# A change to a kernel

A Trainium2 kernel in raw Bass. Each change is traced through the code before it is run; then its result is given, and at the end why.

## The inputs

From the reference program:

~~~python
kernel_name = 'mk_adaln_ffn_d1_seqx_r2_1dd338'
~~~

The reference program's inputs, by name, type and shape:

~~~text
x: float32 [4, 1024, 512]
cond_512: float32 [4, 256]
L0_cond_W: float32 [1536, 512]
L0_cond_b: float32 [512]
L0_ffn_w1: float32 [2048, 512]
L0_ffn_b1: float32 [2048]
L0_ffn_w2: float32 [512, 2048]
L0_ffn_b2: float32 [512]
~~~

## The kernel

This version passes the check below. Parts that the changes do not touch are left out, as marked.

~~~python
from contextlib import ExitStack
import concourse.bass as bass
from concourse import mybir
ALU = mybir.AluOpType
ACT = mybir.ActivationFunctionType
AX = mybir.AxisListType
F32 = mybir.dt.float32
F32R = mybir.dt.float32r
BF16 = mybir.dt.bfloat16
I32 = mybir.dt.int32
I16 = mybir.dt.int16
I8 = mybir.dt.int8
U8 = mybir.dt.uint8
P = 128
TB = 512
EPS = 1e-8
LOWEST = -3.0e38
INT_EDGE = 2.0 ** 31
BANKS = 8
def adaln_quantized_ffn(nc, x, cond, cond_w, cond_b, w1, b1, w2, b2, out):
    B, S, D = x.shape
    C = cond.shape[1]
    F = w1.shape[0]
    T = B * S
    NB = T // TB
    KD = D // P
    FT = F // P
    TJ = TB // P
    KC = 2 * KD
    CK = C // P
    SLOTS = NB // 2
    FQ = FT // 4
    WC = 4 * D
    HB = FT * TB
    assert S == 2 * TB and D == TB and F == WC and NB == 2 * B == 2 * KD and NB % 4 == 0
    x_blocks = x.rearrange("b s d -> (b s) d").rearrange("(n p j) d -> n p (j d)", p=P, j=TJ)
    out_blocks = out.rearrange("b s d -> (b s) d").rearrange("(n p j) d -> n p (j d)", p=P, j=TJ)
# ... lines 38 to 40 left out
    spill = nc.dram_tensor("hidden_spill", [SLOTS, P, HB], F32, kind="Internal").ap()
    with ExitStack() as ctx:
        def sb(name, shape, dt=F32, stack=ctx):
            return stack.enter_context(nc.sbuf_tensor(name, shape, dt))
        def sem(name):
            return ctx.enter_context(nc.semaphore(name))
        ident = sb("ident", [P, P])
        ident_bf = sb("ident_bf", [P, P], BF16)
        ones_row = sb("ones_row", [1, P])
# ... lines 50 to 54 left out
        raw_max = sb("raw_max", [P, NB * KD])
        bias1 = sb("bias1", [P, KD, B])
        bias1_inv = sb("bias1_inv", [P, KD, B])
        top1 = sb("top1", [P, B, KD])
        col = sb("col", [P, 1])
        peak = sb("peak", [1, 2])
        s_in = sb("s_in", [P, 1])
        s_in_inv = sb("s_in_inv", [P, 1])
        wmax = sb("wmax", [P, 2, 4])
# ... lines 64 to 72 left out
        htop = sb("htop", [P, FT])
        s_h = sb("s_h", [P, 1])
        s_h_inv = sb("s_h_inv", [P, 1])
        s_quant = sb("s_quant", [P, FT])
        s2_b = sb("s2_b", [P, D])
        b2_b = sb("b2_b", [P, D])
        steps = sb("steps", [P, 2, 4, TB], I16)
        w1_t = sb("w1_t", [P, KD, F], BF16)
        w2_t = sb("w2_t", [P, FT, D], BF16)
        pool_r = sb("pool_r", [P, NB * 1024])
        pool_q = sb("pool_q", [P, 2 * WC])
        with ExitStack() as first:
            x_in = sb("x_in", [P, 2, TJ, D], F32, first)
            x_hi = sb("x_hi", [P, 2, KD, TB], F32R, first)
            x_lo = sb("x_lo", [P, 2, KD, TB], F32R, first)
            cw_hi = sb("cw_hi", [P, KD, D], F32R, first)
            cw_lo = sb("cw_lo", [P, KD, D], F32R, first)
        hidden = sb("hidden", [P, SLOTS * HB])
        raw = hidden[:, 2 * HB:4 * HB]
        cw_in = pool_r[:, 0:KD * D].rearrange("p (k o) -> p k o", k=KD)
# ... lines 93 to 99 left out
        act_q = pool_r[:, :].bitcast(BF16)
        x_res = pool_r
        w_in = pool_q[:, :].rearrange("p (b c) -> p b c", b=2)
        hid_q = [w1_t[:, :, :].rearrange("p k f -> p (k f)").rearrange("p (f t) -> p f t", t=TB),
                 pool_q[:, :].bitcast(BF16).rearrange("p (f t) -> p f t", t=TB)]
        b2_tmp = steps[:, 1, 0:2, :].bitcast(F32).rearrange("p a b -> p (a b)")
        steps_u8 = steps[:, :, :, :].bitcast(U8).rearrange("p a b t -> p (a b t)")
        bank = [ctx.enter_context(nc.psum_tensor(f"bank{i}", [P, 512], F32)) for i in range(BANKS)]
        XT = bank[0:4]
        REL = bank[4:6]
        WT = [bank[6][:, :].bitcast(BF16), bank[7][:, :].bitcast(BF16)]
        x_landed = [sem("x_landed0"), sem("x_landed1")]
        cw_landed = [sem(f"cw_landed{k}") for k in range(KD)]
        rest_landed = sem("rest_landed")
        rows_landed = sem("rows_landed")
# ... lines 115 to 118 left out
        dve_step = sem("dve_step")
        cols_turned = sem("cols_turned")
        cols_ready = sem("cols_ready")
        cw_hi_ready = sem("cw_hi_ready")
        cw_lo_ready = sem("cw_lo_ready")
        x_turned = sem("x_turned")
        hi_ready = sem("hi_ready")
        lo_ready = sem("lo_ready")
        rel_done = sem("rel_done")
        rel_taken = sem("rel_taken")
# ... lines 129 to 136 left out
        top_ready = sem("top_ready")
        top_turned = sem("top_turned")
        peak_ready = sem("peak_ready")
        peak_spread = sem("peak_spread")
        s_in_ready = sem("s_in_ready")
        act_steps_ready = sem("act_steps_ready")
        act_q_ready = sem("act_q_ready")
        sw2_spread = sem("sw2_spread")
        sw2_copied = sem("sw2_copied")
        h_done = sem("h_done")
        h_taken = sem("h_taken")
        spilled = [sem("spilled0"), sem("spilled1")]
        reloaded = [sem("reloaded0"), sem("reloaded1")]
        xres_landed = [sem("xres_landed0"), sem("xres_landed1")]
        s_quant_ready = sem("s_quant_ready")
        steps_ready = sem("steps_ready")
        hid_ready = sem("hid_ready")
        y_done = sem("y_done")
        y_taken = sem("y_taken")
        sums_ready = sem("sums_ready")
        stored = [sem("stored0"), sem("stored1")]
        block = ctx.enter_context(nc.Block())
        @block.sync
        def _(sp):
            def load_x(n, par):
                sp.dma_start(x_in[:, par, :, :].rearrange("p j d -> p (j d)"),
                             x_blocks[bass.ds(n, 1), :, :].rearrange("a p c -> (a p) c")
                             ).then_inc(x_landed[par], 16)
            def load_w(chunks, n, par):
                dst = w_in[:, par, :]
                src = chunks[bass.ds(n, 1)]
                if chunks is w1_chunks:
                    dst = dst.rearrange("p (j d) -> p j d", j=4)
                    src = src.rearrange("a p j d -> (a p) j d")
                else:
                    src = src.rearrange("a p f -> (a p) f")
                sp.dma_start(dst, src).then_inc(w_landed[par], 16)
            for par in range(2):
                sp.sem_inc(spilled[par], 16)
                sp.sem_inc(reloaded[par], 16)
            load_x(0, 0)
            for k in range(KD):
                sp.dma_start(cw_in[:, k, :], cw_rows[:, k, :]).then_inc(cw_landed[k], 16)
            load_x(1, 1)
# ... lines 181 to 211 left out
            def reload(n, it, par):
                sp.wait_ge(reloaded[par], 16 + 16 * FQ * it)
                for q in range(FQ):
                    sp.wait_ge(hid_ready, 2 + FQ * n + q + 1)
                    sp.dma_start(
                        hidden[:, bass.ds(n * HB + q * 4 * TB, 4 * TB)],
                        spill[bass.ds(n, 1), :, q * 4 * TB:(q + 1) * 4 * TB].rearrange("a p c -> (a p) c")
                    ).then_inc(reloaded[par], 16)
            def store(n, slot, blk, par):
                sp.wait_ge(y_taken, 2 + n + 1)
                sp.dma_start(out_blocks[bass.ds(blk, 1), :, :].rearrange("a p c -> (a p) c"),
                             x_res[:, bass.ds(slot * WC, WC)]).then_inc(stored[par], 16)
# ... lines 224 to 234 left out
            for n in range(SLOTS - 1):
                store(n + SLOTS, n, n, n % 2)
            n = SLOTS - 1
            for j in range(TJ):
                sp.wait_ge(y_taken, 2 + NB - 1 + j + 1)
                sp.dma_start(out_blocks[n, :, j * D:(j + 1) * D],
                             x_res[:, n * WC + j * D:n * WC + (j + 1) * D]).then_inc(stored[1], 16)
            sp.wait_ge(stored[0], 16 * SLOTS)
            sp.wait_ge(stored[1], 16 * (SLOTS - 1 + TJ))
        @block.gpsimd
        def _(pool):
            pool.memset(ident[:, :], 0.0).then_inc(zeroed, 1)
            pool.memset(ident_bf[:, :], 0.0).then_inc(zeroed, 1)
            pool.wait_ge(zeroed, 2)
            for m in (ident, ident_bf):
                pool.affine_select(out=m[:, :], in_=m[:, :], compare_op=ALU.not_equal, fill=1.0, base=0,
                                   pattern=[[-1, P]], channel_multiplier=1).then_inc(ident_ready, 1)
            for k in range(KD):
                pool.wait_ge(cw_landed[k], 16)
                pool.tensor_copy(cw_hi[:, k, :], cw_in[:, k, :]).then_inc(cw_hi_ready, 1)
        @block.tensor
        def _(pe):
            pe.sem_inc(w_turned, 1)
            pe.wait_ge(ident_ready, 2)
            def turn_x(n, it, par, bank_used):
                pe.wait_ge(x_landed[par], 16 * (it + 1))
                for k in range(KD):
                    if bank_used:
                        pe.wait_ge(lo_ready, KD * (n - 1) + k + 1)
                    for j in range(TJ):
                        mm = pe.transpose(XT[k][:, j * P:(j + 1) * P], x_in[:, par, j, k * P:(k + 1) * P],
                                          ident[:, :])
                    mm.then_inc(x_turned, 1)
            def relation(n, par, ot):
                pe.wait_ge(rel_taken, KD * n + ot + 1)
                for k in range(KD):
                    if ot == 0:
                        pe.wait_ge(lo_ready, KD * n + k + 1)
                    for m, (w, v) in enumerate(((cw_hi, x_hi), (cw_hi, x_lo), (cw_lo, x_hi))):
                        mm = pe.matmul(REL[ot % 2][:, :], w[:, k, ot * P:(ot + 1) * P], v[:, par, k, :],
                                       start=(k == 0 and m == 0), stop=(k == KD - 1 and m == 2))
                mm.then_inc(rel_done, 1)
            def turn_w(n, half):
                if half == 0:
                    pe.wait_ge(w_bf_ready, 1 + n + 1)
                pe.wait_ge(w_taken, 1 + 2 * n + half)
                for t in range(8):
                    c = (8 * half + t) * P
                    mm = pe.transpose(WT[half][:, t * P:(t + 1) * P], w_bf[:, c:c + P], ident_bf[:, :])
                mm.then_inc(w_turned, 1)
            turn_x(0, 0, 0, False)
            pe.wait_ge(rows_landed, 48)
            turned = bank[7]
            for k in range(CK):
# ... lines 289 to 292 left out
            with pe.Fori(0, NB // 2 - 1) as it:
                for par in range(2):
                    n = 2 * it + par
                    turn_x(n + 1, it + par, 1 - par, True)
                    for ot in range(KD):
                        relation(n, par, ot)
                    for half in range(2):
                        turn_w(n, half)
            n = NB - 2
            turn_x(n + 1, NB // 2 - 1, 1, True)
            for ot in range(KD):
                relation(n, 0, ot)
            for half in range(2):
                turn_w(n, half)
# ... lines 307 to 313 left out
                                   start=(k == 0), stop=(k == KC - 1))
            mm.then_inc(bias_done, 1)
            n = NB - 1
            for ot in range(KD):
                relation(n, 1, ot)
            for half in range(2):
                turn_w(n, half)
            def spread_peak(count):
                pe.wait_ge(top_ready, count)
                pe.transpose(XT[0][0:1, 0:P], col[:, :], ident[:, :]).then_inc(top_turned, 1)
                pe.wait_ge(peak_ready, count)
                pe.matmul(XT[1][:, 0:1], ones_row[:, :], peak[:, 1:2], start=True, stop=True
                          ).then_inc(peak_spread, 1)
            pe.wait_ge(sw_ready, NB)
            pe.wait_ge(lo_ready, KD * NB)
            for k in range(KD):
                mm = pe.matmul(XT[2][:, k * P:(k + 1) * P], sw2[:, k:k + 1].to_broadcast([P, P]),
                               ident[:, :], start=True, stop=True)
            mm.then_inc(sw2_spread, 1)
            spread_peak(1)
            pe.wait_ge(w_taken, 2 + 2 * NB)
            pe.wait_ge(sw2_copied, 1)
            for rnd in range(2):
                with pe.Fori(0, SLOTS) as slot:
                    n = rnd * SLOTS + slot
                    pe.wait_ge(act_q_ready, 1 + n + 1)
                    for ft in range(FT):
                        pe.wait_ge(h_taken, FT * n + ft + 1)
                        for k in range(KD):
                            mm = pe.matmul(bank[ft % BANKS][:, :], w1_t[:, k, ft * P:(ft + 1) * P],
                                           act_q[:, bass.ds(n * (KD * TB) + k * TB, TB)],
                                           start=(k == 0), stop=(k == KD - 1))
                        mm.then_inc(h_done, 1)
            spread_peak(2)
            pe.sem_inc(y_done, 1)
            def product2(n, par, tiles):
                for ft in range(FT):
                    if ft % 4 == 0:
                        pe.wait_ge(hid_ready, 2 + FQ * n + ft // 4 + 1)
                    for j in tiles:
                        mm = pe.matmul(bank[TJ * par + j][:, :], hid_q[par][:, ft, j * P:(j + 1) * P],
                                       w2_t[:, ft, :], start=(ft == 0), stop=(ft == FT - 1))
                mm.then_inc(y_done, 1)
            with pe.Fori(0, NB // 2 - 1) as it:
                for par in range(2):
                    pe.wait_ge(y_taken, 2 * it + par + 1)
                    product2(2 * it + par, par, range(TJ))
            pe.wait_ge(y_taken, NB - 2 + 1)
            product2(NB - 2, 0, range(TJ))
            pe.wait_ge(y_taken, NB - 1 + 1)
            for j in range(TJ):
                product2(NB - 1, 1, [j])
        @block.scalar
        def _(act):
            def take_hi(n, par):
                for k in range(KD):
                    act.wait_ge(x_turned, KD * n + k + 1)
                    act.activation(x_hi[:, par, k, :], XT[k][:, :], ACT.Copy,
                                   accum_out=xsum[:, bass.ds(n * KD + k, 1)]).then_inc(hi_ready, 1)
            def quantize_w(n, par, w2_rows):
                act.wait_ge(winv_ready, n + 1)
                act.wait_ge(w_bf_ready, 1 + n)
                for j in range(4):
                    act.activation(w_steps[:, j * D:(j + 1) * D], w_in[:, par, j * D:(j + 1) * D], ACT.Copy,
                                   scale=winv[:, par, 0 if w2_rows else j:1 if w2_rows else j + 1]).then_inc(w_steps_ready, 1)
            def take_w1(n, half):
                act.wait_ge(w_turned, 1 + 2 * n + half + 1)
                for j in range(2):
                    ft = 4 * n + 2 * half + j
                    ins = act.activation(
                        w1_t[:, :, bass.ds(ft * P, P)],
                        WT[half][:, j * KD * P:(j + 1) * KD * P].rearrange("p (k f) -> p k f", k=KD), ACT.Copy)
                ins.then_inc(w_taken, 1)
            def take_w2(n, half):
                act.wait_ge(w_turned, 1 + 2 * n + half + 1)
                act.activation(w2_t[:, 8 * half:8 * half + 8, bass.ds((n - KD) * P, P)],
                               WT[half][:, :].rearrange("p (f d) -> p f d", f=8), ACT.Copy
                               ).then_inc(w_taken, 1)
            act.dma_start(cond_rows, cond.rearrange("b (k p) -> b k p", p=P)).then_inc(rows_landed, 16)
            act.dma_start(condb_rows, cond_b.rearrange("(k p) -> k p", p=P)).then_inc(rows_landed, 16)
            act.dma_start(b1_rows, b1.rearrange("(k p) -> k p", p=P)).then_inc(rows_landed, 16)
            act.sem_inc(w_taken, 2)
            act.sem_inc(act_q_ready, 1)
            act.sem_inc(act_steps_ready, SLOTS + 1)
            take_hi(0, 0)
            with act.Fori(0, KD // 2) as it:
                for par in range(2):
                    n = 2 * it + par
# ... lines 402 to 415 left out
            def quantize_act(n, b):
                act.wait_ge(act_q_ready, 1 + n)
                for k in range(KD):
                    ins = act.activation(act_steps[:, k * TB:(k + 1) * TB],
                                         raw[:, bass.ds((n * KD + k) * TB, TB)], ACT.Identity,
                                         scale=s_in_inv[:, 0:1], bias=bias1_inv[:, k, bass.ds(b, 1)])
                ins.then_inc(act_steps_ready, 1)
                act.wait_ge(act_steps_ready, SLOTS + 1 + n + 1)
                act.activation(act_q[:, bass.ds(n * (KD * TB), KD * TB)], act_steps, ACT.Copy
                               ).then_inc(act_q_ready, 1)
# ... lines 426 to 429 left out
            def quantize_hidden(n, slot, q):
                act.wait_ge(hid_ready, FQ * n + q + 1)
                for f in range(4):
                    ft = 4 * q + f
                    ins = act.activation(steps[:, q % 2, f, :], hidden[:, bass.ds(slot * HB + ft * TB, TB)],
                                         ACT.Copy, scale=s_quant[:, ft:ft + 1])
                ins.then_inc(steps_ready, 1)
# ... lines 437 to 452 left out
        def _(dve):
            done = [0]
            def step(ins):
                done[0] += 1
                ins.then_inc(dve_step, 1)
                dve.wait_ge(dve_step, done[0])
            def take_lo(n, par, chunks=range(KD)):
                for k in chunks:
                    dve.wait_ge(hi_ready, KD * n + k + 1)
                    dve.tensor_tensor(x_lo[:, par, k, :], XT[k][:, :], x_hi[:, par, k, :].bitcast(F32),
                                      ALU.subtract).then_inc(lo_ready, 1)
            def take_relation(n, ot):
                dve.wait_ge(rel_done, KD * n + ot + 1)
                dve.tensor_scalar(raw[:, bass.ds((n * KD + ot) * TB, TB)], REL[ot % 2][:, :], 1.0, None,
                                  ALU.mult, ALU.max, accum_out=raw_max[:, bass.ds(n * KD + ot, 1)]
                                  ).then_inc(rel_taken, 1)
            def scale_w(n, it, par, w2_rows):
                base = done[0] + 2 * n
                cols = 1 if w2_rows else 4
                dve.wait_ge(w_landed[par], 16 * (it + 1))
                dve.tensor_reduce(wmax[:, par, 0:cols], w_in[:, par, :].rearrange("p (j d) -> p j d", j=cols),
                                  AX.X, ALU.max, apply_absolute_value=True).then_inc(dve_step, 1)
                dve.wait_ge(dve_step, base + 1)
                dve.tensor_scalar(wmax[:, par, 0:cols], wmax[:, par, 0:cols], EPS, 1.0 / 127.0, ALU.max, ALU.mult
                                  ).then_inc(dve_step, 1)
                dve.wait_ge(dve_step, base + 2)
                dve.tensor_copy(sw2[:, bass.ds(n - KD, 1)] if w2_rows else sw1[:, bass.ds(4 * n, 4)],
                                wmax[:, par, 0:cols]).then_inc(sw_ready, 1)
                dve.reciprocal(winv[:, par, 0:cols], wmax[:, par, 0:cols]).then_inc(winv_ready, 1)
            def cast_w(n):
                dve.wait_ge(w_steps_ready, 4 * (n + 1))
                dve.wait_ge(w_turned, 1 + 2 * n)
                dve.tensor_copy(w_bf, w_steps).then_inc(w_bf_ready, 1)
            step(dve.memset(ones_row[:, :], 1.0))
            step(dve.memset(hmax[:, :], LOWEST))
            dve.sem_inc(rel_taken, 2)
            dve.sem_inc(w_bf_ready, 1)
            for k in range(KD):
                dve.wait_ge(cw_landed[k], 16)
                dve.wait_ge(cw_hi_ready, k + 1)
                dve.tensor_tensor(cw_lo[:, k, :], cw_in[:, k, :], cw_hi[:, k, :].bitcast(F32), ALU.subtract
                                  ).then_inc(cw_lo_ready, 1)
                take_lo(0, 0, [k])
            dve.wait_ge(cols_turned, 1)
            step(dve.tensor_copy(cond_t[:, :, :], bank[7][:, 0:CK * B].rearrange("p (k b) -> p k b", k=CK)))
            step(dve.tensor_copy(condb_col[:, :], bank[7][:, 64:64 + KD]))
            dve.tensor_copy(b1_col[:, :], bank[7][:, 128:128 + FT]).then_inc(cols_ready, 1)
            def phase1_block(n, it, par, w2_rows, last):
                if not last:
                    take_lo(n + 1, 1 - par)
                take_relation(n, 0)
                scale_w(n, it, par, w2_rows)
                take_relation(n, 1)
                take_relation(n, 2)
                cast_w(n)
                if last:
                    done[0] += 2 * NB
                    dve.wait_ge(bias_done, 1)
                    for k in range(KD):
                        ins = dve.tensor_scalar(bias1[:, k, :], XT[0][:, k * B:(k + 1) * B],
                                                condb_col[:, k:k + 1], None, ALU.add)
                    step(ins)
                take_relation(n, 3)
            with dve.Fori(0, KD // 2) as it:
                for par in range(2):
                    phase1_block(2 * it + par, it, par, False, False)
            for n in range(KD, NB - 1):
# ... lines 520 to 524 left out
            dve.tensor_scalar(mean_t[:, :, :], mean_t[:, :, :], 1.0 / S, None, ALU.mult
                              ).then_inc(mean_ready, 1)
            phase1_block(NB - 1, NB // 2 - 1, 1, True, True)
            by_batch = raw_max[:, :].rearrange("p (b h k) -> p h b k", h=2, k=KD)
            dve.wait_ge(rel_taken, 2 + NB * KD)
            step(dve.tensor_tensor(top1[:, :, :], by_batch[:, 0], by_batch[:, 1], ALU.max))
            step(dve.tensor_tensor(top1[:, :, :], top1[:, :, :], bias1[:, :, :].rearrange("p k b -> p b k"),
                                   ALU.add))
            def scale_of(tops, axis, count, scale, inverse):
                dve.tensor_reduce(col[:, :], tops, axis, ALU.max).then_inc(top_ready, 1)
                dve.wait_ge(top_turned, count)
                step(dve.tensor_reduce(peak[:, 0:1], XT[0][0:1, 0:P], AX.X, ALU.max))
                dve.tensor_scalar(peak[:, 1:2], peak[:, 0:1], EPS, 1.0 / 255.0, ALU.max, ALU.mult
                                  ).then_inc(peak_ready, 1)
                dve.wait_ge(peak_spread, count)
                step(dve.tensor_copy(scale[:, :], XT[1][:, 0:1]))
                step(dve.reciprocal(inverse[:, :], scale[:, :]))
            scale_of(top1[:, :, :], AX.XY, 1, s_in, s_in_inv)
            dve.tensor_scalar(bias1_inv[:, :, :], bias1[:, :, :], s_in_inv[:, 0:1], None, ALU.mult
                              ).then_inc(s_in_ready, 1)
            for k in range(KD):
                ins = dve.tensor_scalar(steps[:, 1, k, :], raw[:, k * TB:(k + 1) * TB], bias1[:, k, 0:1],
                                        s_in_inv[:, 0:1], ALU.add, ALU.mult)
            ins.then_inc(act_steps_ready, 1)
            dve.wait_ge(act_steps_ready, SLOTS + 1 + 1)
            dve.tensor_scalar(act_q[:, 0:KD * TB], steps[:, 1, :, :].rearrange("p k t -> p (k t)"), 0.0, 255.0,
                              ALU.max, ALU.min).then_inc(act_q_ready, 1)
            def rounded(value, as_int, kept):
                step(dve.tensor_copy(as_int, value))
                step(dve.tensor_scalar(kept, value, -INT_EDGE, INT_EDGE, ALU.max, ALU.min))
                step(dve.tensor_tensor(value, value, kept, ALU.subtract))
                step(dve.tensor_tensor(value, value, as_int, ALU.add))
# ... lines 557 to 561 left out
            def take_h(n, slot, spill_wait):
                if spill_wait is None:
                    dve.wait_ge(act_steps_ready, 1 + SLOTS * slot)
                else:
                    dve.wait_ge(*spill_wait)
                dve.wait_ge(h_taken, BANKS + FT * n)
                for ft in range(FT):
                    dve.wait_ge(h_done, FT * n + ft + 1)
                    dve.tensor_scalar(hidden[:, bass.ds(slot * HB + ft * TB, TB)], bank[ft % BANKS][:, :],
                                      qb1[:, ft:ft + 1], hmax[:, ft:ft + 1], ALU.add, ALU.max,
                                      accum_out=hmax[:, ft:ft + 1]).then_inc(h_taken, 1)
# ... lines 573 to 581 left out
                    take_h(SLOTS + slot, slot, (spilled[par], 16 + 16 * FQ * (it + 1)))
            dve.wait_ge(h_taken, BANKS + FT * NB)
            step(dve.tensor_tensor(htop[:, :], hmax[:, :], s1[:, :], ALU.mult))
            scale_of(htop[:, :], AX.X, 2, s_h, s_h_inv)
            dve.sem_inc(hid_ready, 2)
            dve.tensor_scalar(s_quant[:, :], s1[:, :], s_h_inv[:, 0:1], None, ALU.mult
                              ).then_inc(s_quant_ready, 1)
            dve.wait_ge(s_quant_ready, 1)
            def cast_hidden(n, q, par, first=False):
                dve.wait_ge(steps_ready, FQ * n + q + 1)
                if q == 0 and not first:
                    dve.wait_ge(y_done, n)
                dve.tensor_scalar(hid_q[par][:, 4 * q:4 * q + 4, :], steps[:, q % 2, :, :], 0.0, 255.0,
                                  ALU.max, ALU.min).then_inc(hid_ready, 1)
            def finish_last():
                n = NB - 1
                xs = [x_res[:, (SLOTS - 1) * WC + j * D:(SLOTS - 1) * WC + (j + 1) * D] for j in range(TJ)]
                dve.wait_ge(xres_landed[1], 16 * SLOTS)
                for j in range(TJ):
                    dve.tensor_tensor(xs[j], xs[j], b2_b[:, :], ALU.add).then_inc(sums_ready, 1)
                for j in range(TJ):
                    y = bank[TJ + j][:, :]
                    dve.wait_ge(y_done, n + 2 + j)
                    dve.tensor_tensor(y, y, s2_b[:, :], ALU.mult).then_inc(sums_ready, 1)
                    dve.wait_ge(sums_ready, 2 * TJ * n + TJ + j + 1)
                    dve.tensor_tensor(xs[j], xs[j], y, ALU.add).then_inc(y_taken, 1)
            def finish(n, par, slot, landed):
                xs = [x_res[:, bass.ds(slot * WC + j * D, D)] for j in range(TJ)]
                ys = [bank[TJ * par + j][:, :] for j in range(TJ)]
                dve.wait_ge(xres_landed[par], landed)
                for j in range(TJ):
                    dve.tensor_tensor(xs[j], xs[j], b2_b[:, :], ALU.add).then_inc(sums_ready, 1)
                dve.wait_ge(y_done, n + 2)
                for j in range(TJ):
                    dve.tensor_tensor(ys[j], ys[j], s2_b[:, :], ALU.mult).then_inc(sums_ready, 1)
                for j in range(TJ):
                    dve.wait_ge(sums_ready, 2 * TJ * n + TJ + j + 1)
                    ins = dve.tensor_tensor(xs[j], xs[j], ys[j], ALU.add)
                ins.then_inc(y_taken, 1)
            dve.sem_inc(y_taken, 1)
            for f in range(4):
                ins = dve.tensor_scalar(steps[:, 0, f, :], hidden[:, f * TB:(f + 1) * TB], s_quant[:, f:f + 1],
                                        None, ALU.mult)
            step(ins)
            cast_hidden(0, 0, 0, first=True)
            step(dve.tensor_scalar(s2_b[:, :], s2_b[:, :], s_h[:, 0:1], None, ALU.mult))
            step(dve.tensor_scalar(b2_b[:, :], b2_b[:, :], s_h_inv[:, 0:1], None, ALU.mult))
            cast_hidden(0, 1, 0, first=True)
            rounded(b2_b[:, :], bank[4][:, :].bitcast(I32), bank[5][:, :])
            cast_hidden(0, 2, 0, first=True)
            step(dve.tensor_tensor(b2_b[:, :], b2_b[:, :], s2_b[:, :], ALU.mult))
            dve.sem_inc(y_taken, 1)
            cast_hidden(0, 3, 0, first=True)
            with dve.Fori(0, SLOTS // 2) as it:
                for par in range(2):
                    n = 2 * it + par
# ... lines 638 to 647 left out
_INS = ['x', 'cond_512', 'L0_cond_W', 'L0_cond_b', 'L0_ffn_w1', 'L0_ffn_b1', 'L0_ffn_w2', 'L0_ffn_b2']
def kernel(**inputs):
# ... lines 650 to 655 left out
    for name in _INS:
        a = _np.ascontiguousarray(inputs[name])
        arrays[f"in_{name}_dram"] = a
        args.append(nc.dram_tensor(f"in_{name}_dram", a.shape, _mybir.dt.from_np(a.dtype), kind="ExternalInput").ap())
    shape = inputs['x'].shape
    args.append(nc.dram_tensor("out_dram", shape, _mybir.dt.float32, kind="ExternalOutput").ap())
# ... lines 662 to 665 left out
~~~

## The check

Each version is built for the chip and then run in the instruction-level simulator with its race detector on. The run must end, and the outputs must be finite and agree with the reference within bounds. A version can fail by a data race, a semaphore race, a deadlock, NaN or inf, wrong values, a read of memory that it has not written, or a refusal by the build. The simulator fills memory that was never written with NaN and refuses most reads of bytes that still belong to an earlier tile.

## Change 1, to the kernel above

~~~diff
--- before.py
+++ after.py
@@ -57,7 +57,7 @@
         bias1_inv = sb("bias1_inv", [P, KD, B])
         top1 = sb("top1", [P, B, KD])
         col = sb("col", [P, 1])
-        peak = sb("peak", [1, 2])
+        peak = sb("peak", [1, 1])
         s_in = sb("s_in", [P, 1])
         s_in_inv = sb("s_in_inv", [P, 1])
         wmax = sb("wmax", [P, 2, 4])
@@ -108,6 +108,7 @@
         XT = bank[0:4]
         REL = bank[4:6]
         WT = [bank[6][:, :].bitcast(BF16), bank[7][:, :].bitcast(BF16)]
+        x0_landed = sem("x0_landed")
         x_landed = [sem("x_landed0"), sem("x_landed1")]
         cw_landed = [sem(f"cw_landed{k}") for k in range(KD)]
         rest_landed = sem("rest_landed")
@@ -140,6 +141,7 @@
         peak_spread = sem("peak_spread")
         s_in_ready = sem("s_in_ready")
         act_steps_ready = sem("act_steps_ready")
+        first_act_ready = sem("first_act_ready")
         act_q_ready = sem("act_q_ready")
         sw2_spread = sem("sw2_spread")
         sw2_copied = sem("sw2_copied")
@@ -150,11 +152,14 @@
         xres_landed = [sem("xres_landed0"), sem("xres_landed1")]
         s_quant_ready = sem("s_quant_ready")
         steps_ready = sem("steps_ready")
+        first_hid_ready = sem("first_hid_ready")
         hid_ready = sem("hid_ready")
         y_done = sem("y_done")
         y_taken = sem("y_taken")
         sums_ready = sem("sums_ready")
         stored = [sem("stored0"), sem("stored1")]
+        last_pieces = [(j, bank[TJ + j], slice(0, D)) for j in range(TJ - 1)]
+        last_pieces += [(TJ - 1, bank[BANKS - 1], slice(0, D // 2)), (TJ - 1, bank[0], slice(D // 2, D))]
         block = ctx.enter_context(nc.Block())
         @block.sync
         def _(sp):
@@ -174,7 +179,10 @@
             for par in range(2):
                 sp.sem_inc(spilled[par], 16)
                 sp.sem_inc(reloaded[par], 16)
-            load_x(0, 0)
+            for h, landed in enumerate((x0_landed, x_landed[0])):
+                half = slice(h * TJ // 2, (h + 1) * TJ // 2)
+                sp.dma_start(x_in[:, 0, half, :].rearrange("p j d -> p (j d)"),
+                             x_blocks[0, :, half.start * D:half.stop * D]).then_inc(landed, 16)
             for k in range(KD):
                 sp.dma_start(cw_in[:, k, :], cw_rows[:, k, :]).then_inc(cw_landed[k], 16)
             load_x(1, 1)
@@ -235,12 +243,13 @@
             for n in range(SLOTS - 1):
                 store(n + SLOTS, n, n, n % 2)
             n = SLOTS - 1
-            for j in range(TJ):
-                sp.wait_ge(y_taken, 2 + NB - 1 + j + 1)
-                sp.dma_start(out_blocks[n, :, j * D:(j + 1) * D],
-                             x_res[:, n * WC + j * D:n * WC + (j + 1) * D]).then_inc(stored[1], 16)
+            for i, (j, _, cols) in enumerate(last_pieces):
+                sp.wait_ge(y_taken, 2 + NB - 1 + i + 1)
+                sp.dma_start(out_blocks[n, :, j * D + cols.start:j * D + cols.stop],
+                             x_res[:, n * WC + j * D + cols.start:n * WC + j * D + cols.stop]
+                             ).then_inc(stored[1], 16)
             sp.wait_ge(stored[0], 16 * SLOTS)
-            sp.wait_ge(stored[1], 16 * (SLOTS - 1 + TJ))
+            sp.wait_ge(stored[1], 16 * (SLOTS - 1 + len(last_pieces)))
         @block.gpsimd
         def _(pool):
             pool.memset(ident[:, :], 0.0).then_inc(zeroed, 1)
@@ -249,18 +258,14 @@
             for m in (ident, ident_bf):
                 pool.affine_select(out=m[:, :], in_=m[:, :], compare_op=ALU.not_equal, fill=1.0, base=0,
                                    pattern=[[-1, P]], channel_multiplier=1).then_inc(ident_ready, 1)
-            for k in range(KD):
-                pool.wait_ge(cw_landed[k], 16)
-                pool.tensor_copy(cw_hi[:, k, :], cw_in[:, k, :]).then_inc(cw_hi_ready, 1)
         @block.tensor
         def _(pe):
             pe.sem_inc(w_turned, 1)
             pe.wait_ge(ident_ready, 2)
-            def turn_x(n, it, par, bank_used):
+            def turn_x(n, it, par):
                 pe.wait_ge(x_landed[par], 16 * (it + 1))
                 for k in range(KD):
-                    if bank_used:
-                        pe.wait_ge(lo_ready, KD * (n - 1) + k + 1)
+                    pe.wait_ge(lo_ready, KD * (n - 1) + k + 1)
                     for j in range(TJ):
                         mm = pe.transpose(XT[k][:, j * P:(j + 1) * P], x_in[:, par, j, k * P:(k + 1) * P],
                                           ident[:, :])
@@ -270,6 +275,7 @@
                 for k in range(KD):
                     if ot == 0:
                         pe.wait_ge(lo_ready, KD * n + k + 1)
+                        pe.wait_ge(cw_lo_ready, k + 1)
                     for m, (w, v) in enumerate(((cw_hi, x_hi), (cw_hi, x_lo), (cw_lo, x_hi))):
                         mm = pe.matmul(REL[ot % 2][:, :], w[:, k, ot * P:(ot + 1) * P], v[:, par, k, :],
                                        start=(k == 0 and m == 0), stop=(k == KD - 1 and m == 2))
@@ -282,7 +288,14 @@
                     c = (8 * half + t) * P
                     mm = pe.transpose(WT[half][:, t * P:(t + 1) * P], w_bf[:, c:c + P], ident_bf[:, :])
                 mm.then_inc(w_turned, 1)
-            turn_x(0, 0, 0, False)
+            for h, landed in enumerate((x0_landed, x_landed[0])):
+                pe.wait_ge(landed, 16)
+                for k in range(KD):
+                    for j in range(h * TJ // 2, (h + 1) * TJ // 2):
+                        mm = pe.transpose(XT[k][:, j * P:(j + 1) * P], x_in[:, 0, j, k * P:(k + 1) * P],
+                                          ident[:, :])
+                    if h == 1:
+                        mm.then_inc(x_turned, 1)
             pe.wait_ge(rows_landed, 48)
             turned = bank[7]
             for k in range(CK):
@@ -293,14 +306,16 @@
             with pe.Fori(0, NB // 2 - 1) as it:
                 for par in range(2):
                     n = 2 * it + par
-                    turn_x(n + 1, it + par, 1 - par, True)
-                    for ot in range(KD):
+                    relation(n, par, 0)
+                    turn_x(n + 1, it + par, 1 - par)
+                    for ot in range(1, KD):
                         relation(n, par, ot)
                     for half in range(2):
                         turn_w(n, half)
             n = NB - 2
-            turn_x(n + 1, NB // 2 - 1, 1, True)
-            for ot in range(KD):
+            relation(n, 0, 0)
+            turn_x(n + 1, NB // 2 - 1, 1)
+            for ot in range(1, KD):
                 relation(n, 0, ot)
             for half in range(2):
                 turn_w(n, half)
@@ -314,59 +329,83 @@
                                    start=(k == 0), stop=(k == KC - 1))
             mm.then_inc(bias_done, 1)
             n = NB - 1
-            for ot in range(KD):
+            for ot in range(KD - 1):
                 relation(n, 1, ot)
             for half in range(2):
                 turn_w(n, half)
-            def spread_peak(count):
-                pe.wait_ge(top_ready, count)
-                pe.transpose(XT[0][0:1, 0:P], col[:, :], ident[:, :]).then_inc(top_turned, 1)
-                pe.wait_ge(peak_ready, count)
-                pe.matmul(XT[1][:, 0:1], ones_row[:, :], peak[:, 1:2], start=True, stop=True
-                          ).then_inc(peak_spread, 1)
             pe.wait_ge(sw_ready, NB)
             pe.wait_ge(lo_ready, KD * NB)
             for k in range(KD):
                 mm = pe.matmul(XT[2][:, k * P:(k + 1) * P], sw2[:, k:k + 1].to_broadcast([P, P]),
                                ident[:, :], start=True, stop=True)
             mm.then_inc(sw2_spread, 1)
+            relation(n, 1, KD - 1)
+            def spread_peak(count):
+                pe.wait_ge(top_ready, count)
+                pe.transpose(XT[0][0:1, 0:P], col[:, :], ident[:, :]).then_inc(top_turned, 1)
+                pe.wait_ge(peak_ready, count)
+                pe.matmul(XT[1][:, 0:1], ones_row[:, :], peak[:, :], start=True, stop=True
+                          ).then_inc(peak_spread, 1)
             spread_peak(1)
             pe.wait_ge(w_taken, 2 + 2 * NB)
             pe.wait_ge(sw2_copied, 1)
-            for rnd in range(2):
-                with pe.Fori(0, SLOTS) as slot:
-                    n = rnd * SLOTS + slot
+            def product1(n, ft):
+                pe.wait_ge(h_taken, FT * n + ft + 1)
+                for k in range(KD):
+                    mm = pe.matmul(bank[ft % BANKS][:, :], w1_t[:, k, ft * P:(ft + 1) * P],
+                                   act_q[:, bass.ds(n * (KD * TB) + k * TB, TB)],
+                                   start=(k == 0), stop=(k == KD - 1))
+                mm.then_inc(h_done, 1)
+            pe.wait_ge(h_taken, BANKS)
+            for k in range(KD):
+                pe.wait_ge(first_act_ready, k + 1)
+                for ft in range(BANKS):
+                    mm = pe.matmul(bank[ft][:, :], w1_t[:, k, ft * P:(ft + 1) * P], act_q[:, k * TB:(k + 1) * TB],
+                                   start=(k == 0), stop=(k == KD - 1))
+                    if k == KD - 1:
+                        mm.then_inc(h_done, 1)
+            for ft in range(BANKS, FT):
+                product1(0, ft)
+            for blocks in ((1, SLOTS), (SLOTS, NB)):
+                with pe.Fori(*blocks) as n:
                     pe.wait_ge(act_q_ready, 1 + n + 1)
                     for ft in range(FT):
-                        pe.wait_ge(h_taken, FT * n + ft + 1)
-                        for k in range(KD):
-                            mm = pe.matmul(bank[ft % BANKS][:, :], w1_t[:, k, ft * P:(ft + 1) * P],
-                                           act_q[:, bass.ds(n * (KD * TB) + k * TB, TB)],
-                                           start=(k == 0), stop=(k == KD - 1))
-                        mm.then_inc(h_done, 1)
+                        product1(n, ft)
             spread_peak(2)
             pe.sem_inc(y_done, 1)
-            def product2(n, par, tiles):
+            def product2(n, par, tiles, first=False):
                 for ft in range(FT):
-                    if ft % 4 == 0:
+                    if first and ft < 4:
+                        pe.wait_ge(first_hid_ready, ft + 1)
+                    elif ft % 4 == 0:
                         pe.wait_ge(hid_ready, 2 + FQ * n + ft // 4 + 1)
                     for j in tiles:
                         mm = pe.matmul(bank[TJ * par + j][:, :], hid_q[par][:, ft, j * P:(j + 1) * P],
                                        w2_t[:, ft, :], start=(ft == 0), stop=(ft == FT - 1))
                 mm.then_inc(y_done, 1)
-            with pe.Fori(0, NB // 2 - 1) as it:
+            for n in range(2):
+                pe.wait_ge(y_taken, n + 1)
+                product2(n, n, range(TJ), first=(n == 0))
+            with pe.Fori(1, NB // 2 - 1) as it:
                 for par in range(2):
                     pe.wait_ge(y_taken, 2 * it + par + 1)
                     product2(2 * it + par, par, range(TJ))
             pe.wait_ge(y_taken, NB - 2 + 1)
             product2(NB - 2, 0, range(TJ))
             pe.wait_ge(y_taken, NB - 1 + 1)
-            for j in range(TJ):
-                product2(NB - 1, 1, [j])
+            for i, (j, y_bank, cols) in enumerate(last_pieces):
+                if i == TJ:
+                    pe.wait_ge(y_taken, NB + 1)
+                for ft in range(FT):
+                    if i == 0 and ft % 4 == 0:
+                        pe.wait_ge(hid_ready, 2 + FQ * (NB - 1) + ft // 4 + 1)
+                    mm = pe.matmul(y_bank[:, cols], hid_q[1][:, ft, j * P:(j + 1) * P], w2_t[:, ft, cols],
+                                   start=(ft == 0), stop=(ft == FT - 1))
+                mm.then_inc(y_done, 1)
         @block.scalar
         def _(act):
-            def take_hi(n, par):
-                for k in range(KD):
+            def take_hi(n, par, chunks=range(KD)):
+                for k in chunks:
                     act.wait_ge(x_turned, KD * n + k + 1)
                     act.activation(x_hi[:, par, k, :], XT[k][:, :], ACT.Copy,
                                    accum_out=xsum[:, bass.ds(n * KD + k, 1)]).then_inc(hi_ready, 1)
@@ -393,9 +432,12 @@
             act.dma_start(condb_rows, cond_b.rearrange("(k p) -> k p", p=P)).then_inc(rows_landed, 16)
             act.dma_start(b1_rows, b1.rearrange("(k p) -> k p", p=P)).then_inc(rows_landed, 16)
             act.sem_inc(w_taken, 2)
-            act.sem_inc(act_q_ready, 1)
+            act.sem_inc(act_q_ready, 2)
             act.sem_inc(act_steps_ready, SLOTS + 1)
-            take_hi(0, 0)
+            for k in range(KD):
+                take_hi(0, 0, [k])
+                act.wait_ge(cw_landed[k], 16)
+                act.activation(cw_hi[:, k, :], cw_in[:, k, :], ACT.Copy).then_inc(cw_hi_ready, 1)
             with act.Fori(0, KD // 2) as it:
                 for par in range(2):
                     n = 2 * it + par
@@ -456,6 +498,10 @@
                 done[0] += 1
                 ins.then_inc(dve_step, 1)
                 dve.wait_ge(dve_step, done[0])
+            def mark(ins):
+                done[0] += 1
+                ins.then_inc(dve_step, 1)
+                return done[0]
             def take_lo(n, par, chunks=range(KD)):
                 for k in chunks:
                     dve.wait_ge(hi_ready, KD * n + k + 1)
@@ -485,23 +531,27 @@
                 dve.tensor_copy(w_bf, w_steps).then_inc(w_bf_ready, 1)
             step(dve.memset(ones_row[:, :], 1.0))
             step(dve.memset(hmax[:, :], LOWEST))
+            step(dve.memset(raw_max[:, :], LOWEST))
             dve.sem_inc(rel_taken, 2)
             dve.sem_inc(w_bf_ready, 1)
             for k in range(KD):
+                take_lo(0, 0, [k])
                 dve.wait_ge(cw_landed[k], 16)
                 dve.wait_ge(cw_hi_ready, k + 1)
                 dve.tensor_tensor(cw_lo[:, k, :], cw_in[:, k, :], cw_hi[:, k, :].bitcast(F32), ALU.subtract
                                   ).then_inc(cw_lo_ready, 1)
-                take_lo(0, 0, [k])
             dve.wait_ge(cols_turned, 1)
             step(dve.tensor_copy(cond_t[:, :, :], bank[7][:, 0:CK * B].rearrange("p (k b) -> p k b", k=CK)))
             step(dve.tensor_copy(condb_col[:, :], bank[7][:, 64:64 + KD]))
             dve.tensor_copy(b1_col[:, :], bank[7][:, 128:128 + FT]).then_inc(cols_ready, 1)
             def phase1_block(n, it, par, w2_rows, last):
-                if not last:
+                if last:
+                    scale_w(n, it, par, w2_rows)
+                    take_relation(n, 0)
+                else:
+                    take_relation(n, 0)
+                    scale_w(n, it, par, w2_rows)
                     take_lo(n + 1, 1 - par)
-                take_relation(n, 0)
-                scale_w(n, it, par, w2_rows)
                 take_relation(n, 1)
                 take_relation(n, 2)
                 cast_w(n)
@@ -512,7 +562,12 @@
                         ins = dve.tensor_scalar(bias1[:, k, :], XT[0][:, k * B:(k + 1) * B],
                                                 condb_col[:, k:k + 1], None, ALU.add)
                     step(ins)
+                    step(dve.tensor_tensor(top1[:, :, :], by_batch[:, 0], by_batch[:, 1], ALU.max))
+                    step(dve.tensor_tensor(top1[:, :, :], top1[:, :, :],
+                                           bias1[:, :, :].rearrange("p k b -> p b k"), ALU.add))
+                    step(dve.tensor_reduce(col[:, :], top1[:, :, :], AX.XY, ALU.max))
                 take_relation(n, 3)
+            by_batch = raw_max[:, :].rearrange("p (b h k) -> p h b k", h=2, k=KD)
             with dve.Fori(0, KD // 2) as it:
                 for par in range(2):
                     phase1_block(2 * it + par, it, par, False, False)
@@ -525,30 +580,36 @@
             dve.tensor_scalar(mean_t[:, :, :], mean_t[:, :, :], 1.0 / S, None, ALU.mult
                               ).then_inc(mean_ready, 1)
             phase1_block(NB - 1, NB // 2 - 1, 1, True, True)
-            by_batch = raw_max[:, :].rearrange("p (b h k) -> p h b k", h=2, k=KD)
-            dve.wait_ge(rel_taken, 2 + NB * KD)
-            step(dve.tensor_tensor(top1[:, :, :], by_batch[:, 0], by_batch[:, 1], ALU.max))
-            step(dve.tensor_tensor(top1[:, :, :], top1[:, :, :], bias1[:, :, :].rearrange("p k b -> p b k"),
-                                   ALU.add))
-            def scale_of(tops, axis, count, scale, inverse):
-                dve.tensor_reduce(col[:, :], tops, axis, ALU.max).then_inc(top_ready, 1)
+            def scale_of(count, scale, inverse):
                 dve.wait_ge(top_turned, count)
-                step(dve.tensor_reduce(peak[:, 0:1], XT[0][0:1, 0:P], AX.X, ALU.max))
-                dve.tensor_scalar(peak[:, 1:2], peak[:, 0:1], EPS, 1.0 / 255.0, ALU.max, ALU.mult
+                row = XT[0][0:1, 0:P]
+                dve.tensor_scalar(row, row, 1.0 / 255.0, EPS / 255.0, ALU.mult, ALU.max, accum_out=peak[:, :]
                                   ).then_inc(peak_ready, 1)
                 dve.wait_ge(peak_spread, count)
-                step(dve.tensor_copy(scale[:, :], XT[1][:, 0:1]))
-                step(dve.reciprocal(inverse[:, :], scale[:, :]))
-            scale_of(top1[:, :, :], AX.XY, 1, s_in, s_in_inv)
-            dve.tensor_scalar(bias1_inv[:, :, :], bias1[:, :, :], s_in_inv[:, 0:1], None, ALU.mult
-                              ).then_inc(s_in_ready, 1)
-            for k in range(KD):
-                ins = dve.tensor_scalar(steps[:, 1, k, :], raw[:, k * TB:(k + 1) * TB], bias1[:, k, 0:1],
-                                        s_in_inv[:, 0:1], ALU.add, ALU.mult)
-            ins.then_inc(act_steps_ready, 1)
-            dve.wait_ge(act_steps_ready, SLOTS + 1 + 1)
-            dve.tensor_scalar(act_q[:, 0:KD * TB], steps[:, 1, :, :].rearrange("p k t -> p (k t)"), 0.0, 255.0,
-                              ALU.max, ALU.min).then_inc(act_q_ready, 1)
+                inverted = mark(dve.reciprocal(inverse[:, :], XT[1][:, 0:1]))
+                copied = mark(dve.tensor_copy(scale[:, :], XT[1][:, 0:1]))
+                return inverted, copied
+            n = NB - 1
+            dve.wait_ge(rel_taken, 2 + NB * KD)
+            dve.tensor_scalar(col[:, :], raw_max[:, NB * KD - 1:NB * KD], bias1[:, KD - 1, B - 1:B], col[:, 0:1],
+                              ALU.add, ALU.max).then_inc(top_ready, 1)
+            inverted, copied = scale_of(1, s_in, s_in_inv)
+            dve.wait_ge(dve_step, inverted)
+            quantized = []
+            for k in range(KD + 1):
+                if k < KD:
+                    quantized.append(mark(dve.tensor_scalar(
+                        steps[:, 1, k, :], raw[:, k * TB:(k + 1) * TB], bias1[:, k, 0:1], s_in_inv[:, 0:1],
+                        ALU.add, ALU.mult)))
+                if k == 0:
+                    dve.tensor_scalar(bias1_inv[:, :, :], bias1[:, :, :], s_in_inv[:, 0:1], None, ALU.mult
+                                      ).then_inc(s_in_ready, 1)
+                if k > 0:
+                    dve.wait_ge(dve_step, quantized[k - 1])
+                    dve.tensor_scalar(act_q[:, (k - 1) * TB:k * TB], steps[:, 1, k - 1, :], 0.0, 255.0,
+                                      ALU.max, ALU.min).then_inc(first_act_ready, 1)
+            dve.sem_inc(act_steps_ready, 1)
+            dve.wait_ge(dve_step, copied)
             def rounded(value, as_int, kept):
                 step(dve.tensor_copy(as_int, value))
                 step(dve.tensor_scalar(kept, value, -INT_EDGE, INT_EDGE, ALU.max, ALU.min))
@@ -582,29 +643,32 @@
                     take_h(SLOTS + slot, slot, (spilled[par], 16 + 16 * FQ * (it + 1)))
             dve.wait_ge(h_taken, BANKS + FT * NB)
             step(dve.tensor_tensor(htop[:, :], hmax[:, :], s1[:, :], ALU.mult))
-            scale_of(htop[:, :], AX.X, 2, s_h, s_h_inv)
+            dve.tensor_reduce(col[:, :], htop[:, :], AX.X, ALU.max).then_inc(top_ready, 1)
+            inverted, copied = scale_of(2, s_h, s_h_inv)
             dve.sem_inc(hid_ready, 2)
+            dve.wait_ge(dve_step, inverted)
             dve.tensor_scalar(s_quant[:, :], s1[:, :], s_h_inv[:, 0:1], None, ALU.mult
                               ).then_inc(s_quant_ready, 1)
             dve.wait_ge(s_quant_ready, 1)
-            def cast_hidden(n, q, par, first=False):
+            def cast_hidden(n, q, par):
                 dve.wait_ge(steps_ready, FQ * n + q + 1)
-                if q == 0 and not first:
+                if q == 0:
                     dve.wait_ge(y_done, n)
                 dve.tensor_scalar(hid_q[par][:, 4 * q:4 * q + 4, :], steps[:, q % 2, :, :], 0.0, 255.0,
                                   ALU.max, ALU.min).then_inc(hid_ready, 1)
             def finish_last():
                 n = NB - 1
-                xs = [x_res[:, (SLOTS - 1) * WC + j * D:(SLOTS - 1) * WC + (j + 1) * D] for j in range(TJ)]
+                base = (SLOTS - 1) * WC
                 dve.wait_ge(xres_landed[1], 16 * SLOTS)
                 for j in range(TJ):
-                    dve.tensor_tensor(xs[j], xs[j], b2_b[:, :], ALU.add).then_inc(sums_ready, 1)
-                for j in range(TJ):
-                    y = bank[TJ + j][:, :]
-                    dve.wait_ge(y_done, n + 2 + j)
-                    dve.tensor_tensor(y, y, s2_b[:, :], ALU.mult).then_inc(sums_ready, 1)
-                    dve.wait_ge(sums_ready, 2 * TJ * n + TJ + j + 1)
-                    dve.tensor_tensor(xs[j], xs[j], y, ALU.add).then_inc(y_taken, 1)
+                    xs = x_res[:, base + j * D:base + (j + 1) * D]
+                    dve.tensor_tensor(xs, xs, b2_b[:, :], ALU.add).then_inc(sums_ready, 1)
+                for i, (j, y_bank, cols) in enumerate(last_pieces):
+                    y, xs = y_bank[:, cols], x_res[:, base + j * D + cols.start:base + j * D + cols.stop]
+                    dve.wait_ge(y_done, n + 2 + i)
+                    dve.tensor_tensor(y, y, s2_b[:, cols], ALU.mult).then_inc(sums_ready, 1)
+                    dve.wait_ge(sums_ready, 2 * TJ * n + TJ + i + 1)
+                    dve.tensor_tensor(xs, xs, y, ALU.add).then_inc(y_taken, 1)
             def finish(n, par, slot, landed):
                 xs = [x_res[:, bass.ds(slot * WC + j * D, D)] for j in range(TJ)]
                 ys = [bank[TJ * par + j][:, :] for j in range(TJ)]
@@ -619,19 +683,26 @@
                     ins = dve.tensor_tensor(xs[j], xs[j], ys[j], ALU.add)
                 ins.then_inc(y_taken, 1)
             dve.sem_inc(y_taken, 1)
-            for f in range(4):
-                ins = dve.tensor_scalar(steps[:, 0, f, :], hidden[:, f * TB:(f + 1) * TB], s_quant[:, f:f + 1],
-                                        None, ALU.mult)
-            step(ins)
-            cast_hidden(0, 0, 0, first=True)
+            quantized = []
+            for f in range(4 + 1):
+                if f < 4:
+                    quantized.append(mark(dve.tensor_scalar(
+                        steps[:, 0, f, :], hidden[:, f * TB:(f + 1) * TB], s_quant[:, f:f + 1], None, ALU.mult)))
+                if f > 0:
+                    dve.wait_ge(dve_step, quantized[f - 1])
+                    dve.tensor_scalar(hid_q[0][:, f - 1, :], steps[:, 0, f - 1, :], 0.0, 255.0,
+                                      ALU.max, ALU.min).then_inc(first_hid_ready, 1)
+            dve.wait_ge(first_hid_ready, 4)
+            dve.sem_inc(hid_ready, 1)
+            dve.wait_ge(dve_step, copied)
             step(dve.tensor_scalar(s2_b[:, :], s2_b[:, :], s_h[:, 0:1], None, ALU.mult))
             step(dve.tensor_scalar(b2_b[:, :], b2_b[:, :], s_h_inv[:, 0:1], None, ALU.mult))
-            cast_hidden(0, 1, 0, first=True)
+            cast_hidden(0, 1, 0)
             rounded(b2_b[:, :], bank[4][:, :].bitcast(I32), bank[5][:, :])
-            cast_hidden(0, 2, 0, first=True)
+            cast_hidden(0, 2, 0)
             step(dve.tensor_tensor(b2_b[:, :], b2_b[:, :], s2_b[:, :], ALU.mult))
             dve.sem_inc(y_taken, 1)
-            cast_hidden(0, 3, 0, first=True)
+            cast_hidden(0, 3, 0)
             with dve.Fori(0, SLOTS // 2) as it:
                 for par in range(2):
                     n = 2 * it + par
~~~

### Trace

1. Hunks in order.
 - `peak` shrinks to [1,1]. New semaphores: `x0_landed`, `first_act_ready`, `first_hid_ready`.
 - `last_pieces` has five entries, the last two being half-width on bank 7 and bank 0.
 - SP: the first x block is loaded in two halves; the last output block is stored in five pieces.
 - Pool: the `cw_hi` copies leave.
 - PE: first transposes by halves; `relation(n,·,0)` before `turn_x(n+1)`; `cw_lo_ready` wait; sw2 spread before the last relation; block 0 of product 1 with k outermost; products 2 of blocks 0 and 1 unrolled; last block by pieces.
 - ACT: makes `cw_hi`; `act_q_ready` starts at 2.
 - DVE: `mark`, memset of `raw_max`, reordered `phase1_block`, early `top1`/`col`, new `scale_of`, chunked first quantization of activations and hidden, `finish_last` by pieces.

2. Sizes follow from the assert and TJ: TB = D = 512, KD = 4, TJ = 4, NB = 8, B = 4, SLOTS = 4, FT = 16, FQ = 4. SBUF does not grow; three semaphores are added.

3. First load. Half 0 covers j = 0..1, x columns 0..1023, raising `x0_landed`; half 1 covers j = 2..3, raising `x_landed[0]` to 16. PE waits for each before its transposes, and `x_turned` rises only in half 1, after both halves of XT[k]. The later `x_landed[par]` wait of `16 * (it + 1)` still counts 16 for block 0.

4. Does anything read `cw_hi` or `cw_lo` early? ACT waits `cw_landed[k]`, writes with Copy into F32R (as it does for `x_hi`), and raises `cw_hi_ready`. DVE waits that, writes `cw_lo`, raises `cw_lo_ready`. DVE now runs `take_lo` first, so `lo_ready` no longer implies `cw_lo`; the added `pe.wait_ge(cw_lo_ready, k + 1)` replaces it and carries `cw_hi` transitively. No cycle: ACT needs only x_turned and DMA, DVE needs only ACT and DMA.

5. Phase 1 order. For n = 0: PE relation(0,0) needs rel_taken 1 (starts 2), then turn_x(1) waits `lo_ready` k+1, already met. DVE takes relation (0,0), scales, then waits hi_ready 5..8 from ACT after turn_x(1). relation(0,1) needs 2; relation(0,2) needs 3, met by the first take. Mid trip n = 3: relation(3,2) needs 15 = 2 + 13 takes, the thirteenth being (3,0). `x_hi[1-par]` is rewritten only after `x_turned` of n+1, which follows relation(n-1) on PE, where matmuls complete in program order. ACT's loop body is left out (lines 402-415); scale_w now precedes take_lo, so neither order of its quantize and take_hi can block on DVE.

6. Last block, n = 7. PE runs relations 0, 1, 2, turn_w, sw2 spread, relation 3. DVE: scale_w, takes 0..2, cast_w, which waits w_turned 15 from turn_w(6). turn_w(7) waits w_bf_ready 9, met by cast_w. The sw2 spread writes XT[2] after lo_ready 32. relation(7,3) needs rel_taken 32 = 2 + 30, the take of (7,1). No cycle. scale_w(7) uses `done[0] + 14`; `done[0] += 16` follows before the new `step` calls, so counts agree.

7. Early maximum: does `top1` read unwritten or stale `raw_max`? Column 31 holds LOWEST from the memset; columns 28..30 were written by earlier DVE instructions. DVE's queue is strict FIFO, and `step(ins)` after the bias adds waits for a later instruction's completion. Column 31 is n = 7, b = 3, h = 1, k = 3; it is added later with `bias1[:, KD - 1, B - 1:B]`, max with `col`, after `rel_taken` 34. The maximum is complete.

8. `scale_of`. In `take_h`, accum forms give op0 on the output and op1 as the reduction with scalar2 as seed. Here row/255 is reduced by max with EPS/255. If scalar2 were instead applied to each element, the maximum would be the same. The row in XT[0] is one PSUM input, fp32 output, legal on DVE. PE rewrites XT[0] only after `peak_ready` and later gates. `peak[:, :]` is [1,1], matching the one matmul column.

9. Is the XT[1] read of `tensor_copy(scale...)` exposed to PE? The first time, DVE waits `quantized[0]`, a later FIFO instruction, before the first `first_act_ready`. The second time, `s_quant_ready` is waited before `y_taken` rises. PE's write to bank 1 follows both. `s_in_inv` reads follow the `inverted` wait; `s_h` reads follow `copied`.

10. First activation block. DVE writes `steps[:, 1, k]`, waits its mark, writes chunk k, raises `first_act_ready`. PE waits h_taken 8, then per k runs eight banks with start at k = 0 and stop at k = 3, raising h_done 1..8 in order. ft 8 waits h_taken 9. The initial 8 comes from lines left out, but `take_h(0)` itself waits 8 before taking anything, so this cannot wait on itself.

11. `act_q_ready` starts at 2: can ACT's block 1 run too soon? It waits 2, may write `act_steps` while DVE still uses `steps[:, 1]`. The definition of `act_steps` is left out; DVE naming `steps[:, 1, ...]` separately suggests another half, though this is not shown. Its quantized write then waits act_steps_ready 7 = 5 + ACT 1 + DVE 1, needing both. After it, act_q_ready is 3, what PE waits for n = 1. A left-out SP wait on `act_q_ready`, or the use of `b2_tmp` in `steps[:, 1, 0:2]`, cannot be checked. take_h slots 2 and 3 wait 9 and 13 = 5 + 8 as before.

12. PE loops cover n = 1..3 and 4..7; h_done reaches 128 in the same order.

13. First hidden block. `hid_ready` is 2, then `sem_inc` after first_hid_ready 4 gives 3; PE's ft = 4 needs 4, from cast (0,1). ACT's q = 2 reuses `steps[:, 0]` at hid_ready 3, after all four DVE reads. `cast_hidden(0, 1..3)` never took the y_done branch, so dropping `first` alters nothing.

14. Product 2: n = 0, 1 unrolled, Fori 1..2 gives 2..5, then 6, 7. Bank 4 and 5 scratch of `rounded` ends before y_taken 2, waited by n = 1.

15. Last pieces. Piece 4 writes bank 0 after y_taken 9 = 2 + seven finishes, so block 6 has been read out. y_done for piece i is 9 + i, matching `n + 2 + i`. sums wait 60 + i + 1 matches 56 + 4 + i + 1. SP waits 10 + i. stored[1] totals 3 + 5 DMAs, as waited. DVE on bank 7 while PE writes bank 0 touches different banks. Columns 0:256 and 256:512 cover the last row group once.

16. No printed line fails. The riskiest new access is ACT's earlier start on `act_steps` with `act_q_ready` preset to 2; its write into `act_q` is closed by `act.wait_ge(act_steps_ready, SLOTS + 1 + n + 1)`, its staging buffer only by an unprinted definition. A pass is expected, a data race there being the main alternative.

Verdict before the run: it passes the check (chance of passing: 83 in 100).

### Result

The version passed the check.

## Why change 1 passed

A near version failed with a data race:

~~~text
RaceCondition: Single-core race (core 0)
READ(pool_q) without proper synchronization with prior op WRITE(pool_q) which is DVE instruction #394, but this READ is only synchronized with DVE instructions through #393.
Prior Instruction I-3892 : DVE TensorScalarPtr wait:S[y_done]>=7 out=[dt.bfloat16@pool_q_set:[[8192, 128], [1, 2048]]] in=[dt.int16@steps_set:[[4096, 128], [1, 2048]], 0, 255] op0=AluOpType.max reverse0=False op1=AluOpType.min reverse1=False apply_transpose=False is_tensor_scalar_addr=False is_scalar_tensor_tensor=False is_tensor_tensor_scan=False negate_second_output=False  update:S[hid_ready]++1
[cut]
~~~

From that version to this one:

~~~diff
--- before.py
+++ after.py
@@ -398,4 +398,6 @@
                     pe.wait_ge(y_taken, NB + 1)
                 for ft in range(FT):
+                    if i == 0 and ft % 4 == 0:
+                        pe.wait_ge(hid_ready, 2 + FQ * (NB - 1) + ft // 4 + 1)
                     mm = pe.matmul(y_bank[:, cols], hid_q[1][:, ft, j * P:(j + 1) * P], w2_t[:, ft, cols],
                                    start=(ft == 0), stop=(ft == FT - 1))
~~~

The fragile place is the last block of product 2. The old kernel ran it through `product2`, whose `pe.wait_ge(hid_ready, 2 + FQ * n + ft // 4 + 1)` held PE until DVE had cast each quarter of the hidden block. The change replaces that call with its own loop over `last_pieces`, so the wait must be written again. Here it is, under `if i == 0 and ft % 4 == 0`: with n = 7 it asks for `hid_ready` 31, 32, 33 and 34. Pieces 1 to 4 reread the same four quarters of `hid_q[1]` later in the same PE stream, so they need no further wait.

The near version lacked these two lines. The message names the DVE write to `pool_q` with `wait:S[y_done]>=7`, 2048 bf16 elements per partition. That is `cast_hidden(7, 0, 1)`, four tiles of 512. The read is likely the first piece's transfer of `hid_q[1]` into PE; the message does not print it. It was ordered only through DVE #393, one instruction short. `pe.wait_ge(y_taken, NB - 1 + 1)` covers finished outputs, not these casts.

The rule comes from the code and the message: a read on one engine needs a wait that covers the other engine's write. That the later quarters would race too without the waits is not run.

On a chip. No chip run of this version is shown, and a pass in the simulator leaves that open.

The trace in hindsight. The forecast was right, but the check nearest the danger was not made. Step 15 counts `y_taken`, `y_done`, the sums, the stores and the banks of the last pieces, and never asks who orders PE's reads of `hid_q[1]` after the casts. Step 16 puts the main risk at `act_steps` instead. Steps 5, 10 and 11 rested partly on left-out lines; the pass settles their doubts for the simulator, including the preset of `act_q_ready` to 2 and the staging buffer `act_steps`.

To carry over. When a loop replaces a call to a helper that contained a semaphore wait, list the helper's waits and find each one again in the new loop, or another wait that covers the same write, with its count worked out for the last block, before the first read of the buffer it guarded.
